# A change to a kernel

A Trainium2 kernel in raw Bass. Each change is traced through the code before it is run; then its result is given, and at the end why.

## The inputs

From the reference program:

~~~python
kernel_name = 'mk_adj_resnorm_d4_adj_256_d163e9'
~~~

The reference program's inputs, by name, type and shape:

~~~text
x: float32 [128, 64, 256]
adj: float32 [64, 64]
L0_gnn_W1: float32 [256, 128]
L0_gnn_b1: float32 [128]
L0_gnn_W2: float32 [128, 256]
L0_gnn_b2: float32 [256]
L1_gnn_Wg0: float32 [256, 256]
L1_gnn_bg0: float32 [256]
L1_gnn_Wg1: float32 [256, 256]
L1_gnn_bg1: float32 [256]
L1_gnn_Wih: float32 [4, 1024, 256]
L1_gnn_Whh: float32 [4, 1024, 256]
L1_gnn_bih: float32 [4, 1024]
L1_gnn_bhh: float32 [4, 1024]
L2_gnn_W1: float32 [512, 256]
L2_gnn_b1: float32 [512]
L2_gnn_g1: float32 [512]
L2_gnn_be1: float32 [512]
L2_gnn_W2: float32 [256, 512]
L2_gnn_b2: float32 [256]
L2_gnn_g2: float32 [256]
L2_gnn_be2: float32 [256]
L3_gnn_Wq: float32 [256, 128]
L3_gnn_bq: float32 [128]
L3_gnn_Wk: float32 [256, 128]
L3_gnn_bk: float32 [128]
L3_gnn_Wv: float32 [256, 128]
L3_gnn_bv: float32 [128]
L3_gnn_Wo: float32 [128, 256]
L3_gnn_bo: float32 [256]
L3_gnn_alpha: float32 []
L3_gnn_gamma: float32 []
~~~

## The kernel

This version passes the check below. Parts that the changes do not touch are left out, as marked.

~~~python
from contextlib import ExitStack
import concourse.bass as bass
import numpy as np
from concourse import mybir
F32, F32R = mybir.dt.float32, mybir.dt.float32r
ALU = mybir.AluOpType
ACT = mybir.ActivationFunctionType
AX_X = mybir.AxisListType.X
NODES = 64
LEAF = 16
LEAVES = NODES // LEAF
FIRST_SWEEPS = 24
# ... lines 13 to 17 left out
BATCH, WIDTH = 128, 256
TOKENS = BATCH * NODES
TILE = 128
TILES = 4
GROUP = TILE * TILES
GROUPS = TOKENS // GROUP
KD = WIDTH // 128
HID0 = 128
HID2 = 512
# ... lines 27 to 31 left out
def tables():
# ... lines 33 to 43 left out
        "step": np.tile(np.arange(128) > 63, (128, 1)),
# ... lines 45 to 57 left out
    at, parts, where = 0, [], {}
# ... lines 59 to 65 left out
class Stage(ExitStack):
# ... lines 67 to 69 left out
    def semaphore(self, name):
        self.semaphores.append(self.enter_context(self.nc.semaphore(name)))
        return self.semaphores[-1]
# ... lines 73 to 88 left out
def tridiagonalise(nc, ctx, t, sym, q, ps, diag, sub, sup):
    def sb(name, shape):
        return ctx.enter_context(nc.sbuf_tensor("td_" + name, shape, F32))
    def sem(name):
        return ctx.semaphore("td_" + name)
# ... lines 94 to 96 left out
        sb(name, [N, N]) for name in ("u_right", "u_minus", "next_old", "next_row", "next_right"))
# ... lines 98 to 102 left out
    S = {name: col[:, i:i + 1] for i, name in enumerate(names)}
# ... lines 104 to 110 left out
    with nc.Block() as block:
        @block.vector
        def _(dve):
# ... lines 114 to 130 left out
            def reflect(i):
# ... lines 132 to 137 left out
                dve.reciprocal(S["inv"], S["norm"]).then_inc(chain, done.one())
                dve.wait_ge(chain, done.n)
                ts(S["norm_twice"], S["norm2"], S["inv"], S["norm"], ALU.mult, ALU.add).then_inc(chain, done.one())
# ... lines 141 to 205 left out
        def _(act):
            def root():
                act.wait_ge(norm2_ready, 1)
                act.sem_clear(norm2_ready)
                act.activation(S["norm"], S["norm2"], ACT.Sqrt).then_inc(norm_ready, 1)
# ... lines 211 to 229 left out
def split_leaves(nc, ctx, t, ps, diag, sub, sup, leaf):
    def sb(name, shape):
        return ctx.enter_context(nc.sbuf_tensor("lf_" + name, shape, F32))
    N = NODES
    chain, cols_ready, rows_ready = (ctx.semaphore("lf_" + s)
# ... lines 235 to 244 left out
    with nc.Block() as block:
        @block.vector
        def _(dve):
# ... lines 248 to 259 left out
            dve.tensor_copy(leaf["norm"], most).then_inc(chain, done.one())
# ... lines 261 to 265 left out
            dve.tensor_scalar(tmp, abssup, t["cut"][:, :], diag, ALU.mult, ALU.subtract).then_inc(chain, done.one())
# ... lines 267 to 287 left out
            dve.tensor_scalar(leaf["turn"], leaf["qr"], 2.0, -1.0, ALU.mult, ALU.add).then_inc(chain, done.one())
# ... lines 289 to 323 left out
def sweep_leaves(nc, ctx, t, ps, leaf):
    N, L, n1 = NODES, LEAF, LEAF - 1
    def sb(name, shape):
        return ctx.enter_context(nc.sbuf_tensor("sw_" + name, shape, F32))
# ... lines 328 to 344 left out
    S = {name: one[:, i:i + 1] for i, name in enumerate(names1)}
    chain, r2_ready, r_ready, y_ready, n_ready, active_ready, total_ready, flag_ready, flag_used = (
        ctx.semaphore("sw_" + s) for s in ("chain", "r2_ready", "r_ready", "y_ready", "n_ready", "active_ready",
# ... lines 348 to 351 left out
    with nc.Block() as block:
        @block.vector
        def _(dve):
# ... lines 355 to 364 left out
            def rotate(part):
# ... lines 366 to 375 left out
                elif part == 3:
                    tt(B["q"][:, 0:n1], B["q1"][:, 0:n1], B["q2"][:, 0:n1], ALU.subtract).then_inc(chain, done.one())
                else:
                    tt(z, B["q"], B["fac"], ALU.mult).then_inc(chain, done.one())
            def sweep():
# ... lines 381 to 411 left out
                tt(B["st"][:, 0:n1], act15, B["t"][:, 0:n1], ALU.subtract).then_inc(chain, done.one())
# ... lines 413 to 423 left out
                ts(S["h"], S["dk"], S["dl"], 0.5, ALU.subtract, ALU.mult).then_inc(chain, done.one())
# ... lines 425 to 429 left out
                tt(S["df"], S["h"], leaf["turn"], ALU.mult).then_inc(chain, done.one())
# ... lines 431 to 435 left out
                tt(S["A"], S["a1"], S["a2"], ALU.is_equal).then_inc(chain, done.one())
                dve.wait_ge(chain, done.n)
                ts(S["g1"], S["A"], leaf["qr"], -2.0, ALU.max, ALU.mult).then_inc(chain, done.one())
                ts(S["g2"], S["A"], leaf["ql"], -2.0, ALU.max, ALU.mult).then_inc(chain, done.one())
# ... lines 440 to 449 left out
                ts(S["nsig"], S["e2"], S["rd"], S["dl"], ALU.mult, ALU.subtract).then_inc(chain, done.one())
# ... lines 451 to 492 left out
                stt(B["u"][:, 0:n1], B["gam"][:, 1:L], S["nsig"], d[:, 1:L], ALU.subtract,
                    ALU.subtract).then_inc(chain, done.one())
                tt(B["nd"][:, 0:n1], B["gam"][:, 0:n1], d[:, 0:n1], ALU.subtract).then_inc(chain, done.one())
                tt(B["nd2"][:, 0:n1], d[:, 1:L], B["gam"][:, 1:L], ALU.subtract).then_inc(chain, done.one())
# ... lines 497 to 565 left out
def merge(nc, ctx, t, ps, leaf, lam, zbig, level):
    N = NODES
    def sb(name, shape):
        return ctx.enter_context(nc.sbuf_tensor(f"mg{level}_" + name, shape, F32))
    couple, zT, s_sb = sb("couple", [N, N]), sb("zT", [N, N]), sb("s", [N, N])
    z, zz, act, drow, ok, t1, t2, rel, vec, junk, junk2, junk3, part = (
# ... lines 572 to 576 left out
    S = {name: one[:, i:i + 1] for i, name in enumerate(names1)}
    chain, couple_ready, z_ready, n2_ready, n_ready, vec_ready, s_ready, s_moved, new_ready, moving_ready, total_ready = (
        ctx.semaphore(f"mg{level}_" + s) for s in (
# ... lines 580 to 587 left out
    with nc.Block() as block:
        @block.vector
        def _(dve):
# ... lines 591 to 623 left out
            ts(part[:, :], act[:, :], S["actc"], None, ALU.mult).then_inc(chain, done.one())
# ... lines 625 to 637 left out
            ts(S["gap"], S["next"], lam, None, ALU.subtract).then_inc(chain, done.one())
# ... lines 639 to 645 left out
            ts(rel[:, :], drow[:, :], lam, None, ALU.subtract).then_inc(chain, done.one())
            ts(junk3[:, :], part[:, :], -BIG, BIG, ALU.mult, ALU.add).then_inc(chain, done.one())
            dve.wait_ge(chain, done.n)
            tt(rel[:, :], rel[:, :], part[:, :], ALU.mult).then_inc(chain, done.one())
# ... lines 650 to 652 left out
            ts(t1[:, :], rel[:, :], S["hgap"], None, ALU.subtract).then_inc(chain, done.one())
# ... lines 654 to 667 left out
            ts(t1[:, :], drow[:, :], lam, S["x"], ALU.subtract, ALU.subtract).then_inc(chain, done.one())
            dve.wait_ge(chain, done.n)
            tt(rel[:, :], t1[:, :], part[:, :], ALU.mult).then_inc(chain, done.one())
# ... lines 671 to 676 left out
            def newton():
                dve.sem_clear(chain)
                done.n = 0
                ts(t1[:, :], rel[:, :], S["root"], None, ALU.subtract).then_inc(chain, done.one())
# ... lines 681 to 704 left out
            tt(S["dz"], S["root"], S["old"], ALU.subtract).then_inc(chain, done.one())
# ... lines 706 to 720 left out
            ts(t1[:, :], rel[:, :], S["root"], None, ALU.subtract).then_inc(chain, done.one())
# ... lines 722 to 771 left out
def eigenvectors(nc, ctx, t, ps, sym, u2):
    N = NODES
    def sb(name, shape):
        return ctx.enter_context(nc.sbuf_tensor("eg_" + name, shape, F32))
# ... lines 776 to 786 left out
    spread_chain = ctx.semaphore("eg_spread")
# ... lines 788 to 799 left out
    chain, q_turned, q_moved, u_ready = (ctx.semaphore("eg_" + s)
# ... lines 801 to 820 left out
def prepare(nc, ctx, t, ps, m, adj, adjT, bg0, alpha, gamma, sym):
    N = NODES
    def sb(name, shape):
        return ctx.enter_context(nc.sbuf_tensor("pr_" + name, shape, F32))
# ... lines 825 to 828 left out
    chain, deg_ready, dinv_ready, cols_ready, rows_ready, half_ready = (
        ctx.semaphore("pr_" + s) for s in (
# ... lines 831 to 833 left out
    with nc.Block() as block:
# ... lines 835 to 849 left out
        def _(dve):
# ... lines 851 to 859 left out
            ts(c["deg"], c["outdeg"], c["indeg"], c["own"], ALU.add, ALU.subtract).then_inc(chain, done.one())
# ... lines 861 to 872 left out
            stt(lap[:, :], ident2[:, :], c["deg"], adj[:, :], ALU.mult, ALU.subtract).then_inc(chain, done.one())
            stt(lapT[:, :], ident2[:, :], c["deg"], adjT[:, :], ALU.mult, ALU.subtract).then_inc(chain, done.one())
# ... lines 875 to 887 left out
            tt(work[:, :], adjT[:, :], ident2[:, :], ALU.subtract).then_inc(chain, done.one())
# ... lines 889 to 895 left out
            ts(m["keep"][:, :], adj[:, :], 0.0, None, ALU.not_equal).then_inc(chain, done.one())
            dve.wait_ge(chain, done.n)
            ts(m["masked"][:, :], m["keep"][:, :], -MASKED, MASKED, ALU.mult, ALU.add).then_inc(chain, done.one())
            dve.wait_ge(chain, done.n)
def spread_vectors(nc, ctx, t, ps, m, u2):
    chain, turned, ready = (ctx.semaphore("sv_" + s) for s in ("chain", "turned", "ready"))
# ... lines 902 to 915 left out
class LayerNorm:
    def __init__(self, nc, ctx, name):
        def sb(n, shape):
            return ctx.enter_context(nc.sbuf_tensor(name + n, shape, F32))
# ... lines 920 to 923 left out
        self.chain, self.var_ready, self.rstd_ready, self.half_ready, self.powered, self.r_free, self.written = (
            ctx.semaphore(name + s) for s in (
# ... lines 926 to 954 left out
    def normalise(self, eng, out, vector=False):
        eng.wait_ge(self.rstd_ready, 1)
        eng.sem_clear(self.rstd_ready)
        eng.sem_clear(self.written)
        for i in range(TILES):
            if vector:
                eng.tensor_scalar(out[:, i, :], self.r[:, i, :], self.rstd[:, i, :], self.shift[:, i, :], ALU.mult,
                                  ALU.add).then_inc(self.written, 1)
            else:
                eng.activation(out[:, i, :], self.r[:, i, :], ACT.Identity, bias=self.shift[:, i, :],
                               scale=self.rstd[:, i, :]).then_inc(self.written, 1)
        eng.wait_ge(self.written, TILES)
        eng.sem_inc(self.r_free, 1)
def group(big, g):
    return big[:, :, bass.ds(g * GROUP, GROUP)]
def tiles(x, g):
    return x[:, bass.ds(g * TILES, TILES), :]
def spectral_and_mixing(nc, ctx, t, ps, m, w, x, residual, big):
    def sb(name, shape):
        return ctx.enter_context(nc.sbuf_tensor("s_" + name, shape, F32))
# ... lines 975 to 977 left out
    ln = LayerNorm(nc, ctx, "s_ln")
    (xin_ready, a0_ready, a0_moved, hid_ready, hid_moved, y_ready, y_moved, z_ready, x1_ready, x1_tostore, x1_stored,
     a1_ready, a1_moved, g_ready, g_summed, h1_ready, b_ready, b_moved, c_ready, c_summed, c_free, chain, xin_free,
     c_used, x1_written, z_free) = (
        ctx.semaphore("s_" + s) for s in (
# ... lines 983 to 988 left out
    with nc.Block() as block:
        @block.tensor
        def _(pe):
            def aggregate(src, mix, out, ready):
                for k in range(KD):
                    for i in range(TILES):
                        mm = pe.matmul(out[:, k, i * TILE:(i + 1) * TILE], src[:, i, k * 128:(k + 1) * 128], mix[:, :],
                                       start=True, stop=True)
                mm.then_inc(ready, 1)
# ... lines 998 to 1047 left out
            def step(layer0, second, third, ahead):
                if layer0:
                    hidden()
                if second:
                    pe.wait_ge(z_free, 1)
                    pe.sem_clear(z_free)
                if third:
                    conv2()
                if second:
                    a1()
                if layer0:
                    out0()
                if second:
                    conv1()
                if layer0:
                    back0(pair_in_use=third)
                if ahead:
                    a0()
                if second:
                    a2()
# ... lines 1068 to 1081 left out
        def _(act):
            def move(src, dst, taken, given, func=ACT.Copy, **more):
                act.wait_ge(taken, 1)
                act.sem_clear(taken)
                act.activation(dst, src, func, **more).then_inc(given, 1)
# ... lines 1087 to 1096 left out
            def relu2(g):
                act.wait_ge(c_summed, 1)
                act.sem_clear(c_summed)
                act.activation(group(big, g), h2sum[:, :, :], ACT.Relu).then_inc(c_used, 1)
            def step(g, layer0, second_group, third_group, ahead):
                if layer0:
                    relu0()
                if third_group:
                    relu2(g - 2)
                if second_group:
                    second()
                    relu1()
                if ahead:
                    first()
                if second_group:
                    third()
# ... lines 1113 to 1115 left out
            with act.Fori(2, GROUPS - 1) as g:
                step(g, True, True, True, True)
            step(GROUPS - 1, True, True, True, False)
            step(GROUPS, False, True, True, False)
            step(GROUPS + 1, False, False, True, False)
        @block.vector
        def _(dve):
# ... lines 1123 to 1127 left out
            def norm0(g):
                dve.wait_ge(z_ready, 1)
                dve.sem_clear(z_ready)
                ln.add(dve, Z, tiles(x, g))
                dve.sem_inc(z_free, 1)
                ln.statistics(dve)
                dve.wait_ge(x1_stored, 1)
                dve.sem_clear(x1_stored)
                ln.normalise(dve, x1, vector=True)
# ... lines 1137 to 1143 left out
            def bias2():
# ... lines 1145 to 1148 left out
                reps = GROUP // NODES
# ... lines 1150 to 1158 left out
            def step(g, layer0, second, third):
                if third:
                    bias2()
                if layer0:
                    bias0()
                if second:
                    bias1()
                if layer0:
                    norm0(g)
            dve.sem_inc(ln.r_free, 1)
# ... lines 1169 to 1171 left out
            with dve.Fori(2, GROUPS) as g:
                step(g, True, True, True)
            step(GROUPS, False, True, True)
            step(GROUPS + 1, False, False, True)
        @block.gpsimd
        def _(pool):
            def stage(g):
                pool.tensor_copy(xin[:, :, :], tiles(x, g)).then_inc(xin_ready, 1)
            ln.begin(pool)
            stage(0)
            with pool.Fori(0, GROUPS - 1) as g:
# ... lines 1183 to 1185 left out
                ln.power(pool)
            ln.power(pool)
        @block.sync
        def _(sp):
            sp.sem_inc(x1_stored, 1)
            with sp.Fori(0, GROUPS) as g:
# ... lines 1192 to 1198 left out
class Windows:
    def __init__(self, big, p):
        self.big, self.p = big, p
# ... lines 1202 to 1206 left out
    def nodes(self, k, u, step):
        flat = self.big[:, k, bass.ds(u * (self.batches * NODES), self.batches * NODES)]
# ... lines 1209 to 1215 left out
def lstm(nc, ctx, ps, big, sources, biases):
    def sb(name, shape):
        return ctx.enter_context(nc.sbuf_tensor("l_" + name, shape, F32))
    PARTS = HIGH, LOW = range(2)
    I, FG, G, O = range(4)
    MATRIX = KD * 4 * WIDTH
# ... lines 1222 to 1225 left out
    first_landed, raw_landed, raw_ready, raw_used = (
        ctx.semaphore("l_" + s) for s in ("first_landed", "raw_landed", "raw_ready", "raw_used"))
    gates_ready, banks_free, h_ready, gates_moved, c_ready, t_ready, act_chain, gates_used = (
        [ctx.semaphore(f"l_{s}{j}") for j in range(KD)] for s in (
            "gates_ready", "banks_free", "h_ready", "gates_moved", "c_ready", "t_ready", "act_chain", "gates_used"))
    nodes_ready, nodes_used = ([ctx.semaphore(f"l_{s}{i}") for i in range(2)] for s in ("nodes_ready", "nodes_used"))
    dve_chain, pool_chain, weights_ready = (
        ctx.semaphore("l_" + s) for s in ("dve_chain", "pool_chain", "weights_ready"))
    def high_of(eng, p, at, src):
        return eng.tensor_copy(weights[p % 2][:, HIGH, bass.ds(at, src.shape[1])].bitcast(F32R), src)
    def low_of(eng, p, at, src):
        high, low = (weights[p % 2][:, part, bass.ds(at, src.shape[1])] for part in PARTS)
        return eng.tensor_tensor(low.bitcast(F32R), src, high, ALU.subtract)
# ... lines 1239 to 1250 left out
    def high_nodes(eng, cut, k, u, step, slot):
        return eng.tensor_copy(cut.windows(nodes_in[:, slot, HIGH, k, :]).bitcast(F32R), cut.nodes(k, u, step))
    def low_nodes(eng, cut, k, u, step, slot):
        return eng.tensor_tensor(cut.windows(nodes_in[:, slot, LOW, k, :]).bitcast(F32R), cut.nodes(k, u, step),
                                 cut.windows(nodes_in[:, slot, HIGH, k, :]), ALU.subtract)
    def gate_order(step):
        return (I, G, O) if step == 0 else (I, G, FG, O)
    cuts = {p: Windows(big, p) for p in range(1, SKIPS + 1)}
    with nc.Block() as block:
        @block.sync
        def _(sp):
            for cut in cuts.values():
                p, rounds = cut.p, cut.rounds
                chunk = 2 * MATRIX // rounds
                if p < SKIPS:
                    if p == 1:
                        sp.sem_inc(raw_used, 1)
                    with sp.Fori(0, rounds) as r:
# ... lines 1269 to 1276 left out
        def _(pe):
            for cut in cuts.values():
# ... lines 1279 to 1283 left out
                def products(j, step, matrix, src, start, stop):
                    for gate in gate_order(step):
                        for k in range(KD):
                            at = matrix * MATRIX + (k * 4 + gate) * WIDTH + j * 128
                            for w_part, part in ((HIGH, HIGH), (HIGH, LOW), (LOW, HIGH)):
                                mm = pe.matmul(ps[:, 4 * j + gate, 0:n], w[:, w_part, at:at + 128].bitcast(F32R),
                                               src[:, part, k, 0:n].bitcast(F32R),
                                               start=start and k == 0 and w_part == part,
                                               stop=stop and k == KD - 1 and w_part == LOW)
                    return mm
                with pe.Fori(0, rounds):
                    for i in range(span * p):
                        step, slot = i % p, i % 2
                        pe.wait_ge(nodes_ready[slot], 1)
                        pe.sem_clear(nodes_ready[slot])
                        for j in range(KD):
                            pe.wait_ge(banks_free[j], 1)
                            pe.sem_clear(banks_free[j])
                            mm = products(j, step, 0, nodes_in[:, slot], True, step == 0)
# ... lines 1303 to 1311 left out
        def _(act):
            for cut in cuts.values():
# ... lines 1314 to 1318 left out
                with act.Fori(0, rounds):
                    for i in range(span * p):
                        for j in range(KD):
# ... lines 1322 to 1339 left out
                            act.activation(gates[:, j, G, 0:n], cell[:, j, 0:n], ACT.Tanh).then_inc(t_ready[j], 1)
        @block.vector
        def _(dve):
            for cut in cuts.values():
# ... lines 1344 to 1357 left out
                def new_state(u, step, j):
                    go, gt = gates[:, j, O, :], gates[:, j, G, :]
                    dve.wait_ge(t_ready[j], 1)
                    dve.sem_clear(t_ready[j])
# ... lines 1362 to 1367 left out
                    else:
                        high, low = (state[:, step % 2, part, j, 0:n] for part in PARTS)
# ... lines 1370 to 1374 left out
                        dve.tensor_tensor(low.bitcast(F32R), h_full[:, j, 0:n], high,
                                          ALU.subtract).then_inc(dve_chain, done.one())
# ... lines 1377 to 1390 left out
                    dve.sem_inc(nodes_ready[0], 1)
                with dve.Fori(0, rounds) as r:
                    for i in range(span * p):
                        for j in range(KD):
                            update_cell(i % p, j)
                            new_state(r * span + i // p, i % p, j)
        @block.gpsimd
        def _(pool):
            def split_nodes(cut, u, step, slot):
                pool.wait_ge(nodes_used[slot], 1)
                pool.sem_clear(nodes_used[slot])
                pool.sem_clear(pool_chain)
                done = Count()
                for k in range(KD):
                    high_nodes(pool, cut, k, u, step, slot).then_inc(pool_chain, done.one())
                pool.wait_ge(pool_chain, done.n)
                for k in range(KD):
                    low_nodes(pool, cut, k, u, step, slot).then_inc(pool_chain, done.one())
                pool.wait_ge(pool_chain, done.n)
                pool.sem_inc(nodes_ready[slot], 1)
            def split_round(cut, r, last=False):
                steps = cut.span * cut.p
                for i in range(1, steps + (0 if last else 1)):
                    split_nodes(cut, r * cut.span + i // cut.p, i % cut.p, i % 2)
                if cut.p < SKIPS:
                    if last:
                        split_nodes(cuts[cut.p + 1], 0, 0, 0)
                    chunk = 2 * MATRIX // cut.rounds
                    pool.wait_ge(raw_ready, 1)
                    pool.sem_clear(raw_ready)
                    pool.sem_clear(pool_chain)
                    high_of(pool, cut.p + 1, r * chunk, raw[:, 0:chunk]).then_inc(pool_chain, 1)
                    pool.wait_ge(pool_chain, 1)
                    low_of(pool, cut.p + 1, r * chunk, raw[:, 0:chunk]).then_inc(pool_chain, 1)
                    pool.wait_ge(pool_chain, 2)
                    pool.sem_inc(raw_used, 1)
            pool.sem_inc(nodes_used[1], 1)
            for cut in cuts.values():
                with pool.Fori(0, cut.rounds - 1) as r:
                    split_round(cut, r)
                split_round(cut, cut.rounds - 1, last=True)
                if cut.p < SKIPS:
                    pool.sem_inc(weights_ready, 1)
# ... lines 1434 to 1445 stand in the diff
    with nc.Block() as block:
        @block.tensor
        def _(pe):
            def turn():
                pe.wait_ge(h_moved, 1)
                pe.sem_clear(h_moved)
                for k in range(KD):
                    for i in range(TILES):
                        mm = pe.transpose(T[:, i, k * 128:(k + 1) * 128], h[:, k, i * TILE:(i + 1) * TILE],
                                          t["ident"][:, :])
                mm.then_inc(t_ready, 1)
            def aggregate():
                pe.wait_ge(x2_ready, 1)
                pe.sem_clear(x2_ready)
                for k in range(KD):
                    for i in range(TILES):
# ... lines 1462 to 1499 stand in the diff
                dve.wait_ge(x_back, 1)
                dve.sem_clear(x_back)
                dve.sem_inc(x_wanted, 1)
                dve.wait_ge(t_ready, 1)
                dve.sem_clear(t_ready)
# ... lines 1505 to 1515 stand in the diff
                dve.sem_clear(chain)
                done = Count()
                for c in range(FC2):
                    dve.bn_stats(stats[:, c, bass.ds(g, 1), :].rearrange("p a b -> p (a b)"),
# ... lines 1520 to 1532 stand in the diff
                pool.wait_ge(x2_tostore, 1)
                pool.sem_clear(x2_tostore)
                pool.tensor_copy(tiles(x, g), x2[:, :, :]).then_inc(x2_stored, 1)
            ln.begin(pool)
            pool.sem_inc(x2_stored, 1)
            ln.power(pool)
            with pool.Fori(1, GROUPS) as g:
                store(g - 1)
                ln.power(pool)
            store(GROUPS - 1)
        @block.sync
        def _(sp):
            with sp.Fori(0, GROUPS) as g:
                sp.dma_start(tiles(x, g), residual[bass.ds(g, 1)].rearrange("o p t d -> (o p) t d")).then_inc(x_landed, 16)
                sp.wait_ge(x_landed, 16)
                sp.sem_clear(x_landed)
                sp.sem_inc(x_back, 1)
                sp.wait_ge(x_wanted, 1)
                sp.sem_clear(x_wanted)
def batch_norm(nc, ctx, name, stats, chunks, bias, gain, shift, scale, offset):
    with Stage(nc) as own:
        def sb(n, shape):
            return own.enter_context(nc.sbuf_tensor(name + n, shape, F32))
        mv, var, half, mean, diff = (sb("mv", [128, chunks, 2]), sb("var", [128, chunks, 1]),
                                     sb("half", [128, chunks, 1]), sb("mean", [128, chunks]), sb("diff", [128, chunks]))
        chain, var_ready, power_ready, half_ready = (own.semaphore(name + s) for s in (
            "chain", "var_ready", "power_ready", "half_ready"))
        with nc.Block() as block:
            @block.vector
            def _(dve):
                done = Count()
                for c in range(chunks):
                    dve.bn_aggr(mv[:, c, :],
                                stats[:, c, :, :].rearrange("p g s -> p (g s)")).then_inc(chain, done.one())
                dve.wait_ge(chain, done.n)
                dve.tensor_tensor(mean[:, :], mv[:, :, 0], bias, ALU.add).then_inc(chain, done.one())
                dve.tensor_scalar(var[:, :, :], mv[:, :, 1:2], NORM_EPS, None, ALU.add).then_inc(var_ready, 1)
                dve.wait_ge(chain, done.n)
                dve.tensor_tensor(diff[:, :], bias, mean[:, :], ALU.subtract).then_inc(chain, done.one())
                dve.wait_ge(power_ready, 1)
                dve.tensor_tensor(scale, var[:, :, 0], gain, ALU.mult).then_inc(chain, done.one())
                dve.wait_ge(chain, done.n)
                dve.tensor_tensor(diff[:, :], diff[:, :], scale, ALU.mult).then_inc(chain, done.one())
# ... lines 1576 to 1584 left out
def split_weights(nc, ctx, raw, parts):
    chain = ctx.semaphore("sp_chain")
    with nc.Block() as block:
        @block.vector
        def _(dve):
            done = Count()
            for src, dst in zip(raw, parts):
                dve.tensor_copy(dst[:, 0, :].bitcast(F32R), src).then_inc(chain, done.one())
                dve.wait_ge(chain, done.n)
                dve.tensor_tensor(dst[:, 1, :].bitcast(F32R), src, dst[:, 0, :], ALU.subtract).then_inc(chain, done.one())
            dve.wait_ge(chain, done.n)
def normalised_products(nc, ctx, ps, w, big, scale, offset, stats):
    def sb(name, shape):
        return ctx.enter_context(nc.sbuf_tensor("n_" + name, shape, F32))
    PARTS = HIGH, LOW = range(2)
    agg, h, h_full = sb("agg", [128, 2, 2, KD, GROUP]), sb("h", [128, 2, FC2, GROUP]), sb("h_full", [128, FC2, GROUP])
    f_ready, h_ready, full_ready = ([ctx.semaphore(f"n_{s}{c}") for c in range(FC2)] for s in (
        "f_ready", "h_ready", "full_ready"))
    agg_ready = [ctx.semaphore(f"n_agg_ready{i}") for i in range(2)]
    o_ready, o_moved, o_seen, o_tostats, chain, act_chain = (ctx.semaphore("n_" + s) for s in (
        "o_ready", "o_moved", "o_seen", "o_tostats", "chain", "act_chain"))
    W, O = ps[:, 0:4, :], ps[:, 4:6, :]
    PASSES = ((HIGH, HIGH), (HIGH, LOW), (LOW, HIGH))
    with nc.Block() as block:
        @block.tensor
        def _(pe):
            def widen(slot):
                pe.wait_ge(agg_ready[slot], 1)
                pe.sem_clear(agg_ready[slot])
                for c in range(FC2):
                    for k in range(KD):
                        at = k * HID2 + c * 128
                        for w_part, part in PASSES:
                            mm = pe.matmul(W[:, c, :], w["w1"][:, w_part, at:at + 128].bitcast(F32R),
                                           agg[:, slot, part, k, :].bitcast(F32R),
                                           start=k == 0 and w_part == part, stop=k == KD - 1 and w_part == LOW)
                    mm.then_inc(f_ready[c], 1)
            def narrow():
                pe.wait_ge(o_moved, 1)
                pe.sem_clear(o_moved)
                for c in range(FC2):
                    pe.wait_ge(h_ready[c], 1)
                    pe.sem_clear(h_ready[c])
                    for j in range(KD):
                        at = c * WIDTH + j * 128
                        for w_part, part in PASSES:
                            mm = pe.matmul(O[:, j, :], w["w2"][:, w_part, at:at + 128].bitcast(F32R),
                                           h[:, part, c, :].bitcast(F32R),
                                           start=c == 0 and w_part == part, stop=c == FC2 - 1 and w_part == LOW)
                mm.then_inc(o_ready, 1)
            with pe.Fori(0, GROUPS // 2):
                for slot in range(2):
                    widen(slot)
                    narrow()
        @block.scalar
        def _(act):
            act.sem_inc(o_moved, 1)
            with act.Fori(0, GROUPS) as g:
                for c in range(FC2):
                    act.wait_ge(f_ready[c], 1)
                    act.sem_clear(f_ready[c])
                    act.activation(h[:, HIGH, c, :].bitcast(F32R), W[:, c, :], ACT.Relu, bias=offset[:, c:c + 1],
                                   scale=scale[:, c:c + 1])
                    act.activation(h_full[:, c, :], W[:, c, :], ACT.Relu, bias=offset[:, c:c + 1],
# ... lines 1649 to 1651 left out
                act.activation(group(big, g), O, ACT.Copy).then_inc(act_chain, 1)
# ... lines 1653 to 1659 left out
        def _(dve):
            def split(g, slot):
                dve.sem_clear(chain)
                dve.tensor_copy(agg[:, slot, HIGH].bitcast(F32R), group(big, g)).then_inc(chain, 1)
                dve.wait_ge(chain, 1)
                dve.tensor_tensor(agg[:, slot, LOW].bitcast(F32R), group(big, g), agg[:, slot, HIGH],
                                  ALU.subtract).then_inc(agg_ready[slot], 1)
            def step(g, slot, more=True):
                for c in range(FC2):
                    dve.wait_ge(full_ready[c], 1)
                    dve.sem_clear(full_ready[c])
                    dve.tensor_tensor(h[:, LOW, c, :].bitcast(F32R), h_full[:, c, :], h[:, HIGH, c, :],
                                      ALU.subtract).then_inc(h_ready[c], 1)
                if more:
                    split(g + 2, slot)
                dve.wait_ge(o_tostats, 1)
                dve.sem_clear(o_tostats)
                dve.sem_clear(chain)
                done = Count()
                for j in range(KD):
                    dve.bn_stats(stats[:, j, bass.ds(g, 1), :].rearrange("p a b -> p (a b)"),
                                 group(big, g)[:, j, :]).then_inc(chain, done.one())
                dve.wait_ge(chain, done.n)
                dve.sem_inc(o_seen, 1)
            dve.sem_inc(o_seen, 1)
            for slot in range(2):
                split(slot, slot)
            with dve.Fori(0, GROUPS // 2 - 1) as pair:
                for slot in range(2):
                    step(pair * 2 + slot, slot)
            for slot in range(2):
                step(GROUPS - 2 + slot, slot, more=False)
def attention(nc, ctx, t, ps, m, w, x, big, scale, offset, out):
    def sb(name, shape):
        return ctx.enter_context(nc.sbuf_tensor("a_" + name, shape, F32))
    def sems(names):
        return (ctx.semaphore("a_" + s) for s in names.split())
    h, x3, xT = sb("h", [128, KD, GROUP]), sb("x3", [128, TILES, WIDTH]), sb("xT", [128, KD, GROUP])
    q, k_, v = sb("q", [128, GROUP]), sb("k", [128, GROUP]), sb("v", [128, TILES, HEAD])
    s, s2, top, e, den, rden = (sb("s", [128, TILES, NODES]), sb("s2", [128, TILES, NODES]), sb("top", [128, TILES, 1]),
                                sb("e", [128, TILES, TILE]), sb("den", [128, TILES]), sb("rden", [128, 2, TILES]))
    eT, av, refined, xb = (sb("eT", [128, TILES, TILE]), sb("av", [128, GROUP]), sb("refined", [128, TILES, WIDTH]),
# ... lines 1702 to 1704 left out
    (h_moved, h_free, t_ready, x3_ready, x3_tostore, x3_stored, x3t_ready, xT_moved, q_ready, q_moved, v_ready, v_moved,
     s_ready, s_used, centred, e_ready, e_tosum, eT_ready, eT_moved, av_ready, av_moved, r_ready, r_moved, xb_ready,
     xb_used, f_ready, f_used, y_ready, y_free, written, chain, e_free, act_chain, pool_chain, t_used) = sems(
        "h_moved h_free t_ready x3_ready x3_tostore x3_stored x3t_ready xT_moved q_ready q_moved v_ready v_moved "
        "s_ready s_used centred e_ready e_tosum eT_ready eT_moved av_ready av_moved r_ready r_moved xb_ready "
        "xb_used f_ready f_used y_ready y_free written chain e_free act_chain pool_chain t_used")
    pairs = [ps[:, 2 * i:2 * i + 2, :] for i in range(4)]
    XT, R, T, F, QK = pairs[0], pairs[1], pairs[2], pairs[0], pairs[1]
    R, T, F = (pair.rearrange("p a (b n) -> p (a b) n", b=2) for pair in (R, T, F))
    Q, K, S = QK[:, 0, :], QK[:, 1, :], pairs[2][:, 0, 0:TILES * NODES].rearrange("p (a n) -> p a n", a=TILES)
# ... lines 1715 to 1719 left out
    with nc.Block() as block:
        @block.tensor
        def _(pe):
            def turn(pair_in_use):
                if pair_in_use:
                    pe.wait_ge(s_used, 1)
                    pe.sem_clear(s_used)
                pe.wait_ge(h_moved, 1)
                pe.sem_clear(h_moved)
                for k in range(KD):
                    for i in range(TILES):
                        mm = pe.transpose(T[:, i, k * 128:(k + 1) * 128], h[:, k, i * TILE:(i + 1) * TILE],
                                          t["ident"][:, :])
                mm.then_inc(t_ready, 1)
# ... lines 1734 to 1785 left out
            def finish():
# ... lines 1787 to 1790 left out
                mm.then_inc(f_ready, 1)
            def step(joins, projects, attends, ends, first=0):
                if projects:
                    turn_x3(pair_in_use=first > 2)
                if ends:
                    refine()
                if joins:
                    turn(pair_in_use=first > 1)
                if attends:
                    turn_e()
                if ends:
                    finish()
                if projects:
                    project_qk()
                if attends:
                    attend()
                if projects:
                    project_v()
                if joins:
                    pe.wait_ge(t_used, 1)
                    pe.sem_clear(t_used)
                if projects:
                    scores()
# ... lines 1814 to 1816 left out
            with pe.Fori(3, GROUPS):
# ... lines 1818 to 1822 left out
        def _(act):
            def move(src, dst, taken, given):
                act.wait_ge(taken, 1)
                act.sem_clear(taken)
                act.activation(dst, src, ACT.Copy).then_inc(given, 1)
            def fetch(g, first=False):
                if not first:
                    act.wait_ge(h_free, 1)
                    act.sem_clear(h_free)
                act.sem_clear(act_chain)
                for k in range(KD):
                    act.activation(h[:, k, :], group(big, g)[:, k, :], ACT.Identity, bias=offset[:, k:k + 1],
                                   scale=scale[:, k:k + 1]).then_inc(act_chain, 1)
                act.wait_ge(act_chain, KD)
                act.sem_inc(h_moved, 1)
# ... lines 1838 to 1860 left out
            def norm1():
                act.wait_ge(x3_stored, 1)
                act.sem_clear(x3_stored)
                ln1.normalise(act, x3)
                act.sem_inc(x3_ready, 1)
                act.sem_inc(x3_tostore, 1)
            def norm2():
                act.wait_ge(y_free, 1)
                act.sem_clear(y_free)
                ln2.normalise(act, y)
                act.sem_inc(y_ready, 1)
            def step(g, joins, projects, attends, ends, more=True):
                if projects:
                    move_xT()
                if attends:
                    exponentials()
                    move_e()
                if joins:
                    norm1()
                if projects:
                    move_qk()
                if attends:
                    move_av()
                if joins and more:
                    fetch(g + 1)
                if ends:
                    norm2()
# ... lines 1888 to 1902 left out
        def _(dve):
            def join(g):
                dve.wait_ge(t_ready, 1)
                dve.sem_clear(t_ready)
                ln1.add(dve, T, tiles(x, g))
                dve.sem_inc(h_free, 1)
# ... lines 1909 to 1915 left out
            def softmax():
# ... lines 1917 to 1924 left out
                dve.tensor_tensor(s2[:, :, :], s[:, :, :], m["keep"][:, None, :].to_broadcast(wide),
                                  ALU.mult).then_inc(chain, done.one())
# ... lines 1927 to 1932 left out
                dve.tensor_tensor(s[:, :, :], s2[:, :, :], top[:, :, :].to_broadcast(wide),
                                  ALU.subtract).then_inc(centred, 1)
# ... lines 1935 to 1956 left out
            def close(g):
                dve.wait_ge(f_ready, 1)
                dve.sem_clear(f_ready)
# ... lines 1960 to 1962 left out
            def step(g, joins, projects, attends, ends):
                if attends:
                    softmax()
                if ends:
                    move_refined()
                if joins:
                    join(g)
                if attends:
                    sums()
                if ends:
                    close(g - 3)
                if projects:
                    move_v()
# ... lines 1976 to 2026 left out
def kernel_body(nc, x_in, adj_in, adjT_in, tab_in, W, out, where):
    with Stage(nc) as ctx:
        def sb(name, shape, stack=ctx):
            return stack.enter_context(nc.sbuf_tensor(name, shape, F32))
        big = sb("big", [128, KD, TOKENS])
        residual = nc.dram_tensor("residual", (GROUPS, 128, TILES, WIDTH), F32, kind="Internal").ap()
        ps = ctx.enter_context(nc.psum_tensor("ps", [128, 8, 512], F32))
# ... lines 2034 to 2038 left out
        loaded = ctx.semaphore("loaded")
        x_loaded = ctx.semaphore("x_loaded")
        w_loaded = ctx.semaphore("w_loaded")
# ... lines 2042 to 2046 left out
        c, at = {}, 0
# ... lines 2048 to 2052 left out
        with Stage(nc) as first:
# ... lines 2054 to 2056 left out
            with nc.Block() as block:
                @block.sync
                def _(sp):
# ... lines 2060 to 2065 left out
                    sp.dma_start(bg0[:, :], W["L1_gnn_bg0"].partition_broadcast(128)).then_inc(loaded, 16)
                    for i, name in enumerate(("L3_gnn_alpha", "L3_gnn_gamma")):
                        sp.dma_start(scalars[:, i:i + 1], W[name].partition_broadcast(128)).then_inc(loaded, 16)
# ... lines 2069 to 2075 left out
                def _(act):
                    with nc.allow_non_contiguous_dma(reason="small biases"):
                        for name, src in (("b1", "L0_gnn_b1"), ("bg1", "L1_gnn_bg1"), ("b2_1", "L2_gnn_b1"),
# ... lines 2079 to 2081 left out
                            act.dma_start(c[name], W[src].rearrange("(c q) -> q c", q=128)).then_inc(w_loaded, 16)
                        for i, src in enumerate(("L1_gnn_bih", "L1_gnn_bhh")):
                            for p in range(SKIPS):
                                act.dma_start(biases2[:, i, p, :],
                                              W[src][p].rearrange("(c q) -> q c", q=128)).then_inc(w_loaded, 16)
# ... lines 2087 to 2089 left out
        with Stage(nc) as second:
            w = {"w1": sb("w1", [128, KD, HID0], second), "w2": sb("w2", [128, WIDTH], second),
                 "wg0": sb("wg0", [128, KD, WIDTH], second), "wg1": sb("wg1", [128, KD, WIDTH], second),
                 "b2": sb("b2", [128, WIDTH], second), "b1": c["b1"], "bg1": c["bg1"]}
            landed = second.semaphore("w0_landed")
            with nc.Block() as block:
                @block.sync
                def _(sp):
                    sp.dma_start(w["w1"][:, :, :], W["L0_gnn_W1"].rearrange("(k p) n -> p k n", p=128)).then_inc(landed, 16)
                    sp.dma_start(w["w2"][:, :], W["L0_gnn_W2"]).then_inc(landed, 16)
                    sp.dma_start(w["wg0"][:, :, :], W["L1_gnn_Wg0"].rearrange("(k p) n -> p k n", p=128)).then_inc(landed, 16)
                    sp.dma_start(w["wg1"][:, :, :], W["L1_gnn_Wg1"].rearrange("(k p) n -> p k n", p=128)).then_inc(landed, 16)
                    sp.dma_start(w["b2"][:, :], W["L0_gnn_b2"].partition_broadcast(128)).then_inc(landed, 16)
# ... lines 2103 to 2107 left out
        with Stage(nc) as third:
            bias_chain = third.semaphore("lstm_bias")
# ... lines 2110 to 2117 left out
        with Stage(nc) as fourth:
            w = {"w1t": sb("w1t", [128, KD, HID2], fourth), "w2t": sb("w2t", [128, FC2, WIDTH], fourth),
                 "w1": sb("w1_parts", [128, 2, KD * HID2], fourth), "w2": sb("w2_parts", [128, 2, FC2 * WIDTH], fourth)}
            stats1, stats2 = sb("stats1", [128, FC2, GROUPS, 6], fourth), sb("stats2", [128, KD, GROUPS, 6], fourth)
            landed = fourth.semaphore("w2_landed")
            with nc.Block() as block:
                @block.sync
                def _(sp):
                    sp.dma_start(w["w1t"][:, :, :], W["L2_gnn_W1T"].rearrange("(k p) n -> p k n", p=128)).then_inc(landed, 16)
                    sp.dma_start(w["w2t"][:, :, :], W["L2_gnn_W2T"].rearrange("(k p) n -> p k n", p=128)).then_inc(landed, 16)
# ... lines 2128 to 2134 left out
        with Stage(nc) as fifth:
# ... lines 2136 to 2138 left out
            landed = fifth.semaphore("w3_landed")
            with nc.Block() as block:
                @block.sync
                def _(sp):
                    for name in ("q", "k", "v"):
                        sp.dma_start(w["w" + name][:, :, :],
                                     W["L3_gnn_W" + name].rearrange("(k p) n -> p k n", p=128)).then_inc(landed, 16)
                    sp.dma_start(w["wo"][:, :], W["L3_gnn_Wo"]).then_inc(landed, 16)
                    sp.dma_start(w["bv"][:, :], W["L3_gnn_bv"].partition_broadcast(128)).then_inc(landed, 16)
                    sp.dma_start(w["bo"][:, :], W["L3_gnn_bo"].partition_broadcast(128)).then_inc(landed, 16)
# ... lines 2149 to 2158 left out
    both = np.stack([np.asarray(inputs[name]) for name in _LSTM]).reshape(2, SKIPS, 4 * WIDTH, KD, 128)
# ... lines 2160 to 2176 left out
~~~

## The check

Each version is built for the chip and then run in the instruction-level simulator with its race detector on. The run must end, and the outputs must be finite and agree with the reference within bounds. A version can fail by a data race, a semaphore race, a deadlock, NaN or inf, wrong values, a read of memory that it has not written, or a refusal by the build. The simulator fills memory that was never written with NaN and refuses most reads of bytes that still belong to an earlier tile. The race detector takes semaphore waits and drains, with what follows from them, as order. Queue order serves between TensorE's matmuls and transposes, except in the row-tile case below; on another engine it does not order a compute instruction's write after an earlier compute instruction's read, whatever the distance. It also counts as data races, when nothing orders them, two engines on one PSUM bank and 32-partition quadrant, reads included; two matmuls from different row tiles of one tiling mode into one bank and quadrant; and two Pool instructions in which different Q7 cores both read or both write the same 16 partitions, the cores being counted from each operand's start partition. A wait on an engine's compute instruction covers its earlier compute instructions. Most reads of SBUF or PSUM bytes last written under another tensor's name are refused, padding included.

## Change 1, to the kernel above

~~~diff
--- before.py
+++ after.py
@@ -1434,12 +1434,15 @@
 def join_and_aggregate(nc, ctx, t, ps, m, w, x, residual, big, stats):
     def sb(name, shape):
         return ctx.enter_context(nc.sbuf_tensor("j_" + name, shape, F32))
+    HIGH, LOW = range(2)
     h, x2 = sb("h", [128, KD, GROUP]), sb("x2", [128, TILES, WIDTH])
+    agg = sb("agg", [128, 2, 2, KD, GROUP])
     ln = LayerNorm(nc, ctx, "j_ln")
-    h_moved, t_ready, x2_ready, x2_tostore, x2_stored, a_ready, a_moved, f_ready, f_free = (
+    h_moved, t_ready, x2_ready, x2_tostore, x2_stored, a_ready, f_ready, f_free = (
         ctx.semaphore("j_" + s) for s in (
-            "h_moved", "t_ready", "x2_ready", "x2_tostore", "x2_stored", "a_ready", "a_moved", "f_ready", "f_free"))
+            "h_moved", "t_ready", "x2_ready", "x2_tostore", "x2_stored", "a_ready", "f_ready", "f_free"))
     chain = ctx.semaphore("j_chain")
+    agg_ready, a_kept = ([ctx.semaphore(f"j_{s}{i}") for i in range(2)] for s in ("agg_ready", "a_kept"))
     h_free, x_wanted, x_landed, x_back = (ctx.semaphore("j_" + s) for s in ("h_free", "x_wanted", "x_landed", "x_back"))
     T = ps[:, 0:2, :].rearrange("p a (b n) -> p (a b) n", b=2)
     A, W = ps[:, 2:4, :], ps[:, 4:8, :]
@@ -1462,38 +1465,64 @@
                         mm = pe.matmul(A[:, k, i * TILE:(i + 1) * TILE], x2[:, i, k * 128:(k + 1) * 128],
                                        m["hatT"][:, :], start=True, stop=True)
                 mm.then_inc(a_ready, 1)
-            def widen(g):
-                pe.wait_ge(a_moved, 1)
-                pe.sem_clear(a_moved)
+            def widen(slot):
+                pe.wait_ge(agg_ready[slot], 1)
+                pe.sem_clear(agg_ready[slot])
                 pe.wait_ge(f_free, 1)
                 pe.sem_clear(f_free)
                 for c in range(FC2):
                     for k in range(KD):
-                        mm = pe.matmul(W[:, c, :], w["w1t"][:, k, c * 128:(c + 1) * 128], group(big, g)[:, k, :],
-                                       start=k == 0, stop=k == KD - 1)
+                        at = k * HID2 + c * 128
+                        for w_part, part in ((HIGH, HIGH), (HIGH, LOW), (LOW, HIGH)):
+                            mm = pe.matmul(W[:, c, :], w["w1"][:, w_part, at:at + 128].bitcast(F32R),
+                                           agg[:, slot, part, k, :].bitcast(F32R),
+                                           start=k == 0 and w_part == part, stop=k == KD - 1 and w_part == LOW)
                 mm.then_inc(f_ready, 1)
-            turn()
-            with pe.Fori(1, GROUPS) as g:
-                aggregate()
-                turn()
-                widen(g - 1)
-            aggregate()
-            widen(GROUPS - 1)
+            def step(g, joins, aggregates, widens):
+                if joins:
+                    turn()
+                if aggregates:
+                    aggregate()
+                if widens:
+                    widen(g % 2)
+            for g in range(4):
+                step(g, True, g > 0, g > 1)
+            with pe.Fori(2, GROUPS // 2):
+                for i in range(2):
+                    step(i, True, True, True)
+            step(GROUPS, False, True, True)
+            step(GROUPS + 1, False, False, True)
         @block.scalar
         def _(act):
             def fetch(g):
                 act.activation(h[:, :, :], group(big, g), ACT.Copy).then_inc(h_moved, 1)
-            def keep(g):
+            def keep(g, slot):
                 act.wait_ge(a_ready, 1)
                 act.sem_clear(a_ready)
-                act.activation(group(big, g), A, ACT.Copy).then_inc(a_moved, 1)
+                act.activation(agg[:, slot, HIGH].bitcast(F32R), A, ACT.Copy)
+                act.activation(group(big, g), A, ACT.Copy).then_inc(a_kept[slot], 1)
+            def step(g, slot, joins, more, aggregates):
+                if aggregates:
+                    keep(g - 1, slot)
+                if more:
+                    act.wait_ge(h_free, 1)
+                    act.sem_clear(h_free)
+                    fetch(g + 1)
+                if joins:
+                    act.wait_ge(x2_stored, 1)
+                    act.sem_clear(x2_stored)
+                    ln.normalise(act, x2)
+                    act.sem_inc(x2_ready, 1)
+                    act.sem_inc(x2_tostore, 1)
             fetch(0)
-            with act.Fori(1, GROUPS) as g:
-                act.wait_ge(h_free, 1)
-                act.sem_clear(h_free)
-                fetch(g)
-                keep(g - 1)
-            keep(GROUPS - 1)
+            for g in range(4):
+                step(g, (g + 1) % 2, True, True, g > 0)
+            with act.Fori(2, GROUPS // 2 - 1) as pair:
+                for i in range(2):
+                    step(pair * 2 + i, (i + 1) % 2, True, True, True)
+            step(GROUPS - 2, 1, True, True, True)
+            step(GROUPS - 1, 0, True, False, True)
+            step(GROUPS, 1, False, False, True)
         @block.vector
         def _(dve):
             def norm(g):
@@ -1505,11 +1534,11 @@
                 ln.add(dve, T, tiles(x, g))
                 dve.sem_inc(h_free, 1)
                 ln.statistics(dve)
-                dve.wait_ge(x2_stored, 1)
-                dve.sem_clear(x2_stored)
-                ln.normalise(dve, x2, vector=True)
-                dve.sem_inc(x2_ready, 1)
-                dve.sem_inc(x2_tostore, 1)
+            def low(g, slot):
+                dve.wait_ge(a_kept[slot], 1)
+                dve.sem_clear(a_kept[slot])
+                dve.tensor_tensor(agg[:, slot, LOW].bitcast(F32R), group(big, g), agg[:, slot, HIGH],
+                                  ALU.subtract).then_inc(agg_ready[slot], 1)
             def measure(g):
                 dve.wait_ge(f_ready, 1)
                 dve.sem_clear(f_ready)
@@ -1520,13 +1549,23 @@
                                  W[:, c, :]).then_inc(chain, done.one())
                 dve.wait_ge(chain, done.n)
                 dve.sem_inc(f_free, 1)
+            def step(g, slot, joins, aggregates, measures):
+                if measures:
+                    measure(g - 3)
+                if joins:
+                    norm(g)
+                if aggregates:
+                    low(g - 1, slot)
             dve.sem_inc(ln.r_free, 1)
             dve.sem_inc(f_free, 1)
-            norm(0)
-            with dve.Fori(1, GROUPS) as g:
-                norm(g)
-                measure(g - 1)
-            measure(GROUPS - 1)
+            for g in range(4):
+                step(g, (g + 1) % 2, True, g > 0, g > 2)
+            with dve.Fori(2, GROUPS // 2) as pair:
+                for i in range(2):
+                    step(pair * 2 + i, (i + 1) % 2, True, True, True)
+            step(GROUPS, 1, False, True, True)
+            for g in (GROUPS + 1, GROUPS + 2):
+                step(g, 0, False, False, True)
         @block.gpsimd
         def _(pool):
             def store(g):
~~~

### Trace

1. Hunks in order. (a) Allocation: `agg` [128,2,2,KD,512] is new, `a_moved` goes, and `agg_ready[2]` and `a_kept[2]` arrive. (b) PE: `widen` takes a slot and reads `w["w1"]` and `agg` as F32R in three passes into `W` (banks 4-7); `step` delays widening by one more group. (c) ACT: `keep` writes `agg[:, slot, HIGH]` and `group(big, g)` from `A` (banks 2-3); ACT now also normalises into `x2`. (d) DVE: `norm` loses its normalise and `low` is added. (e) DVE schedule: `measure(g - 3)`, `norm(g)`, `low(g - 1, slot)`.

2. Constants and space. TOKENS = 8192, GROUP = 512, GROUPS = 16, KD = 2. `agg` takes 2·2·2·512·4 = 16384 bytes per partition. With `h` and `x2` (4096 each) that is 24576 plus the LayerNorm. `normalised_products`, which takes the same `w`, holds `agg` 16384, `h` 16384 and `h_full` 8192, or 40960. The new stage stays well below that peak if the LayerNorm takes a few 4 KiB buffers. Its exact size is left out.

3. PE trips. Prologue: g=0 turn; g=1 turn, aggregate; g=2 turn, aggregate, widen(0); g=3 turn, aggregate, widen(1). `Fori(2, 8)` with two bodies gives 12 steps, g=4..15, slots 0,1. Then step 16 aggregates and widens slot 0, and step 17 widens slot 1. Turns 16, aggregates 3+12+1 = 16, widens 2+12+2 = 16. Step g widens group g-2 in slot g%2, so group j always uses slot j%2.

4. ACT trips. Step g keeps g-1 in slot (g+1)%2 = (g-1)%2. Prologue: keep 0,1,2 and fetch 1..4 after `fetch(0)`. `Fori(2, 7)` covers g=4..13: keep 3..12, fetch 5..14. Step 14: keep(13, 1), fetch(15). Step 15: keep(14, 0). Step 16: keep(15, 1). That makes 16 keeps, 16 fetches and 16 normalises.

5. DVE trips. g=1 low(0,0), g=2 low(1,1), g=3 measure(0) and low(2,0). Loop g=4..15: measure 1..12, low 3..14; i=0 has slot 1 for an odd group. Step 16: measure(13), low(15,1). Steps 17 and 18: measure 14 and 15. Every count is 16, and the stats index matches the group that PE widened.

6. Can ACT overwrite `agg[:, slot, HIGH]` of group j-2 while PE still reads it? keep(j) waits `a_ready` from aggregate(j), issued in PE step j+1. widen(j-2) stands in PE step j, before it. The check says a wait on a compute instruction covers the engine's earlier compute instructions, so those matmuls are finished. Both halves are ordered.

7. The HIGH activation has no increment of its own. The following `group(big, g)` activation increments `a_kept[slot]`, and DVE's wait on it covers the earlier ACT instruction. PE gets HIGH through `agg_ready` after DVE. The missing increment does no harm.

8. `A` reuse: aggregate(j) in PE step j+1 waits x2_ready(j). ACT step j runs keep(j-1) first, then `ln.normalise(act, x2)`, whose `eng.wait_ge(self.written, TILES)` covers keep's PSUM reads, then `act.sem_inc(x2_ready, 1)`. Banks 2-3 are therefore not shared in time.

9. `x2` reuse: normalise(j) overwrites what aggregate(j-1) reads, but keep(j-1) in the same ACT step has waited a_ready(j-1). Pool's read is closed by `act.wait_ge(x2_stored, 1)`; the first trip uses Pool's initial increment.

10. `T` and `h`: fetch(g+1) waits h_free(g), incremented after `ln.add` reads `T`, and turn(g+1) waits h_moved. keep(j) overwrites big group j, which fetch(j) read earlier on ACT; h_moved(j) to PE and back through a_ready(j) orders that write after the read.

11. LayerNorm on a new engine. ACT waits and clears `rstd_ready`, and returns `r_free` after its reads of `r`. Does `ln.add` for g+1 wait `r_free`? That body is left out. The printed initial `dve.sem_inc(ln.r_free, 1)` fits such a wait, and attention's `ln1.add(dve, ...)` with `ln1.normalise(act, x3)` splits the work in this same way. The printed lines show no conflict. The bias and scale are [128,1] operands, legal for an ACTIVATE.

12. Deadlock? DVE step g: measure(g-3) needs PE step g-1, which needs x2_ready(g-2) from ACT step g-2 and low(g-3) from DVE step g-2. norm(g) needs turn(g), whose h_moved(g) comes from ACT step g-1 after a_ready(g-2) in PE step g-1 and h_free(g-1). It also needs r_free(g-1), from ACT step g-1, fed by DVE step g-1. low(g-1) needs aggregate(g-1) in PE step g, standing before widen(g-2). widen(g-2) needs f_free from measure(g-3), which DVE issues first in step g. Pool's store(g-1) precedes power(g) and needs only normalise(g-1). All edges go backwards, the tail included: widen(15) in step 17 needs measure(14), which is DVE step 17 after f_ready(14) from PE step 16.

13. Semaphore reuse. `agg_ready[slot]` rises for j+2 only after a_kept(j+2), after a_ready(j+2), after PE cleared it in widen(j). `a_kept[slot]` rises for j+2 after DVE's clear in low(j), through agg_ready(j) and PE. x2_ready(j+1) follows a_ready(j), which follows PE's clear. a_ready(j+1) follows x2_ready(j+1), which follows ACT's clear. f_ready and f_free alternate one for one, with f_free starting at 1. One surplus h_free remains after group 15, meeting no wait here. None can reach 2 or lose an increment.

14. `w["w1"]`: who writes it before this stage? `split_weights` writes the parts, but its call lies in left-out lines 2128 to 2134, so its place before the join cannot be read. The offset `k * HID2 + c * 128` equals the one in `normalised_products`. Its largest slice is 896:1024 of 1024.

15. Accumulation: start is true only for k=0 with (HIGH, HIGH), and stop only for k=1 with (LOW, HIGH). Each c owns one 512-word bank, so one clearing matmul per bank fits the Trainium skill's PSUM page on `first_mm`. High·high + high·low + low·high keeps nearly full precision; the low part is `group(big, g)` minus HIGH, both from the same `A`. DVE reads two SBUF inputs at partition 0 and writes SBUF.

16. Weighing: the riskiest new access is ACT's write of `agg[:, slot, HIGH]` against PE's widen two groups back, closed by `act.wait_ge(a_ready, 1)` following that widen in PE's queue. What remains are the unseen `split_weights` call and the LayerNorm internals. The forecast is that the version will pass.

Verdict before the run: it passes the check (chance of passing: 87 in 100).

### Result

The version passed the check.

## Why change 1 passed

A near version failed with a data race:

~~~text
PsumBankConflict: PSUM bank conflict (core 0): PE WRITE(ps) and the earlier DVE READ(ps) both use PSUM bank 2, partitions 0-31, and nothing orders them: the earlier instruction is DVE instruction #7003 and engine PE is only synchronized with DVE instructions through #7002.
Prior Instruction I-7223 : DVE TensorTensor out=[dt.float32r@j_agg_set+1024:[[4096, 128], [1, 1024]]] in=[dt.float32@ps_set+1024:[[4096, 128], [1, 1024]], dt.float32@j_agg_set:[[4096, 128], [1, 1024]]] op=AluOpType.subtract  update:S[j_agg_ready0]++1
[cut]
~~~

From that version to this one (the hunks that bear on the fault; 2 others are left out):

~~~diff
--- before.py
+++ after.py
@@ -1536,10 +1535,8 @@
                 dve.sem_inc(h_free, 1)
                 ln.statistics(dve)
-            def low(slot):
-                dve.wait_ge(a_high, 1)
-                dve.sem_clear(a_high)
-                dve.wait_ge(a_kept, 1)
-                dve.sem_clear(a_kept)
-                dve.tensor_tensor(agg[:, slot, LOW].bitcast(F32R), A, agg[:, slot, HIGH],
+            def low(g, slot):
+                dve.wait_ge(a_kept[slot], 1)
+                dve.sem_clear(a_kept[slot])
+                dve.tensor_tensor(agg[:, slot, LOW].bitcast(F32R), group(big, g), agg[:, slot, HIGH],
                                   ALU.subtract).then_inc(agg_ready[slot], 1)
             def measure(g):
@@ -1559,5 +1556,5 @@
                     norm(g)
                 if aggregates:
-                    low(slot)
+                    low(g - 1, slot)
             dve.sem_inc(ln.r_free, 1)
             dve.sem_inc(f_free, 1)
~~~

The easiest place to break was bank 2, half of `A`, between one group's last reader and the next `aggregate`. Here `A` has one reading engine, ACT. ACT step j runs `keep(g - 1, slot)`, then `ln.normalise(act, x2)`, which waits on `written`, then `act.sem_inc(x2_ready, 1)`. PE's `pe.wait_ge(x2_ready, 1)` before aggregate(j) therefore covers both reads of group j-1.

The near version's `low(slot)` subtracted from `A` on DVE. The message names that `TensorTensor`, with `ps_set+1024` as input and `j_agg_ready0` as update, against a PE write to bank 2. In DVE step j, `low` follows `norm`. The statistics that lead to x2_ready(j) therefore precede it, and PE meets `agg_ready` only in `widen`, after `aggregate`. PE was thus synchronised through #7002 while the read was #7003.

The passing line reads `group(big, g)` instead. ACT writes it before `a_kept[slot]`, and no later line printed for this stage overwrites that group.

The deciding rule is that PE and DVE on one PSUM bank and 32-partition quadrant need an order. The message and check state it, and the Trainium skill's PSUM page reports a collision error on trn2. The near version on a chip is not run.

The trace in hindsight. The forecast was right. Step 8 decided it: it puts both ACT reads of `A` before x2_ready(j), the one signal aggregate(j) waits for. It did not say outright that DVE no longer touches `A`, though step 15 takes the low part from `group(big, g)`. Recounted: 16 turns, aggregates, widens, keeps, fetches, normalises, lows and measures; 24576 against 40960 bytes; last weight slice 896:1024. Steps 2, 11 and 14 leaned on left-out lines: the LayerNorm size, whether `ln.add` waits `r_free`, and the place of `split_weights`. The pass settles these, the last two for the simulator only.

To carry over. When a second engine is given a read of a PSUM tile, check that the next matmul's wait before overwriting that bank follows this reader too; a semaphore the matmul engine meets only after that write does not protect it.
